# A change to a kernel

A Trainium2 kernel in raw Bass. Each change is traced through the code before it is run; then its result is given, and at the end why.

## The inputs

From the reference program:

~~~python
kernel_name = 'mk_macaron_d1_jaxref_r8_d86179'
_drawn_inputs = setup_inputs
def setup_inputs(seed: int=0):
    np.random.seed(seed)
    _w = jnp.asarray
    def _L0_attn_setup():
        import jax, jax.numpy as jnp
        import numpy as np
        import math
        D_MODEL, D_C, D_R, NH = (128, 128, 32, 16)
        HD = D_MODEL // NH
        B, T = (2, 256)
        def _rope_tables(T, d_R):
            inv_freq = 1.0 / 10000.0 ** (jnp.arange(0, d_R, 2, dtype=jnp.float32) / d_R)
            t = jnp.arange(T, dtype=jnp.float32)
            freqs = jnp.outer(t, inv_freq)
            return (jnp.cos(freqs), jnp.sin(freqs))
        def _rotary_apply(x, cos, sin):
            d = x.shape[-1]
            x1, x2 = (x[..., :d // 2], x[..., d // 2:])
            return jnp.concatenate([x1 * cos - x2 * sin, x2 * cos + x1 * sin], axis=-1)
        key = jax.random.key(seed)
        ks = jax.random.split(key, 8)
        s = lambda fan_in: 1.0 / math.sqrt(fan_in)
        return {'x': jax.random.normal(ks[0], (B, T, D_MODEL), jnp.float32), 'W_kv_down': jax.random.normal(ks[1], (D_MODEL, D_C), jnp.float32) * s(D_MODEL), 'W_k_up': jax.random.normal(ks[2], (D_C, D_MODEL), jnp.float32) * s(D_C), 'W_v_up': jax.random.normal(ks[3], (D_C, D_MODEL), jnp.float32) * s(D_C), 'W_q': jax.random.normal(ks[4], (D_MODEL, D_MODEL), jnp.float32) * s(D_MODEL), 'W_q_rope': jax.random.normal(ks[5], (D_MODEL, D_R), jnp.float32) * s(D_MODEL), 'W_k_rope': jax.random.normal(ks[6], (D_C, D_R), jnp.float32) * s(D_C), 'W_o': jax.random.normal(ks[7], (D_MODEL, D_MODEL), jnp.float32) * s(D_MODEL)}
    _L0_attn_in = _L0_attn_setup()
    def _L0_ffn_setup():
        import jax, jax.numpy as jnp
        import numpy as np
        TOP_K = 8
        NUM_EXPERTS = 32
        CAPACITY = 128
        key = jax.random.key(seed)
        k1, k2, k3, k4 = jax.random.split(key, 4)
        B, S, H, E, F = (2, 128, 128, NUM_EXPERTS, 96)
        return {'hidden_states': jax.random.normal(k1, (B, S, H), dtype=jnp.float32), 'gate_weight': jax.random.normal(k2, (E, H), dtype=jnp.float32) * 0.02, 'gate_up_proj': jax.random.normal(k3, (E, 2 * F, H), dtype=jnp.float32) * 0.02, 'down_proj': jax.random.normal(k4, (E, H, F), dtype=jnp.float32) * 0.02}
    _L0_ffn_in = _L0_ffn_setup()
    _d = {'L0_attn_x': _L0_attn_in['x'], 'L0_attn_W_kv_down': _L0_attn_in['W_kv_down'], 'L0_attn_W_k_up': _L0_attn_in['W_k_up'], 'L0_attn_W_v_up': _L0_attn_in['W_v_up'], 'L0_attn_W_q': _L0_attn_in['W_q'], 'L0_attn_W_q_rope': _L0_attn_in['W_q_rope'], 'L0_attn_W_k_rope': _L0_attn_in['W_k_rope'], 'L0_attn_W_o': _L0_attn_in['W_o'], 'L0_ffn_gate_weight': _L0_ffn_in['gate_weight'], 'L0_ffn_gate_up_proj': _L0_ffn_in['gate_up_proj'], 'L0_ffn_down_proj': _L0_ffn_in['down_proj']}
    _x0 = _d['L0_attn_x']
    _d['L0_attn_x'] = jax.random.normal(jax.random.fold_in(jax.random.key(seed), 1), (2, 1024, 128), dtype=_x0.dtype)
    del _x0
    return _d
def setup_inputs(seed=0):
    import zlib
    import numpy as np
    out = dict(_drawn_inputs(seed))
    spreads = {}
    factors = {'L0_ffn_gate_weight': 8.0, 'L0_ffn_gate_up_proj': 8.0, 'L0_ffn_down_proj': 8.0}
    for name, (base, spread) in spreads.items():
        noise = np.random.default_rng([zlib.crc32(name.encode()), seed]).standard_normal(out[name].shape)
        drawn = base * np.exp(spread * noise) if base else spread * noise
        out[name] = jnp.asarray(drawn.astype(out[name].dtype))
    for name, factor in factors.items():
        out[name] = (out[name] * factor).astype(out[name].dtype)
    return out
~~~

## The kernel

This version passes the check below. Parts that the changes do not touch are left out, as marked.

~~~python
from contextlib import ExitStack
import numpy as np
import concourse.bass as bass
from concourse import mybir
F32 = mybir.dt.float32
F32R = mybir.dt.float32r
BF16 = mybir.dt.bfloat16
ALU = mybir.AluOpType
ACT = mybir.ActivationFunctionType
AX = mybir.AxisListType
P = 128
B, T, D = 2, 1024, 128
N = B * T
NT = N // P
TB = T // P
NH, HD, DR = 16, 8, 32
E, F, TOPK, CAP = 32, 96, 8, 128
CE = 4
NCH = E // CE
BANK = 512
NPAIR = NH // 2
# ... lines 22 to 24 left out
VW = 32
SCALE = 1.0 / float(np.sqrt(HD + DR))
EPS = 1e-5
UNROUTED = 4096.0
MASKED = -1e30
LOWEST = -3e38
TAKEN = -1e38
NG = 4
TG = NT // NG
LEAST = CAP * E // TOPK // P + 1
NEAR = (LEAST + 1) * P
RING = 2
# ... lines 37 to 43 stand in the diff
NS = len(STEPS)
DIAG = [n for n, (j, i) in enumerate(STEPS) if i * P >= j * BANK]
UNITS = []
for jt in range(TB):
    for o in range(0, (jt + 1) * P, BANK):
        w = min(BANK, (jt + 1) * P - o)
        nq = BANK // w if BANK % w == 0 else 1
# ... lines 51 to 72 stand in the diff
ORDER = ((0, 1, 2, 3), YORDER, HORDER)
TORDER = ((0, 1, 2, 3), YORDER, HORDER, HORDER)
WBANK = (6, 7, 2, 3)
LBANK = ((2, 7), (6, 7))
PBANK = ((2, 3), (6, 5))
VALUES = [4 * NC + 2 + 4 * g for g in range(NG)]
NOPES = [(0, 0), (1, 0), (0, 2), (1, 2), (0, 1), (1, 1), (0, 3), (1, 3)]
ASM = [(side, c, h) for side in range(2) for h in range(2) for c in range(N // BANK)]
ASMBANK = ((2, 3, 4, 5), (0, 6, 7, 2), (3, 4, 5, 1), (0, 6, 7, 2))
NB = 6
BYDVE = [3] + [k for k in range(N // BANK, len(ASM)) if k % 4 >= 2]
def asm_outs(k):
    return k + 1 - sum(1 for v in BYDVE if v <= k), sum(1 for v in BYDVE if v <= k)
def build(nc, x_in, w_kv_down, w_k_up, w_v_up, w_q, w_q_rope, w_k_rope, w_o,
# ... lines 87 to 98 left out
    with ctx:
        guT_d = nc.dram_tensor("guT_d", [NCH, P, CE * 2 * F], F32).ap()
        dnT_d = nc.dram_tensor("dnT_d", [NCH, F, CE * D], F32).ap()
        kn_d = nc.dram_tensor("kn_d", [2, NH * HD, N], F32).ap()
        qn_d = nc.dram_tensor("qn_d", [2, NH * HD, N], F32).ap()
        x = sb("x", [P, NT, D])
        xn = sb("xn", [P, NT, D])
        xnT = sb("xnT", [D, N])
        sq = sb("sq", [P, 4, P])
        ident = sq[:, 0, :]
# ... lines 109 to 114 left out
        gate_n = sb("gate_n", [E, D])
        gateT = sb("gateT", [D, E])
# ... lines 117 to 124 left out
        wat = sb("wat", [P, 5, D])
# ... lines 126 to 131 left out
        unit = sb("unit", [P, 1])
# ... lines 133 to 170 left out
        place = [sb(f"place{q}", [P, NEAR], F32R, moe) for q in range(CE)]
# ... lines 172 to 176 left out
        Vst = [sb(f"Vst{p}", [P, NT, 2, VW], F32, att) for p in range(RING)]
        Kst = [[sb(f"Kst{p}{h}", [P, N], F32R, att) for h in range(2)] for p in range(RING)]
        Qst = [[sb(f"Qst{p}{h}", [P, N], F32R, att) for h in range(2)] for p in range(RING)]
        mxh = [sb(f"mxh{o}", [P, 4, TH], F32, att) for o in range(3)]
        mx = sb("mx", [P, 4, TH], F32, att)
        shf = [sb(f"shf{j}", [4 * TH, P], F32R, att) for j in range(HALFQ)]
# ... lines 183 to 197 left out
        probs = [sb(f"probs{p}", [P, 4, BANK], F32, att) for p in range(RING)]
        oS = [sb(f"oS{j}", [P, BANK], F32, att) for j in range(2)]
        att.close()
        attn = xn
        ps = ctx.enter_context(nc.psum_tensor("ps", [P, 8, BANK], F32))
# ... lines 203 to 212 left out
        turned, xnT_ready, logits_done = sem("turned"), sem("xnT_ready"), sem("logits_done")
# ... lines 214 to 230 left out
        nope_stored = [sem(f"nope_stored{u}") for u in range(2 * NC)]
        low_done, lowh_ready, lowl_ready, asm_done, asm_act, asm_dve = (
            sem(n) for n in ("low_done", "lowh_ready", "lowl_ready", "asm_done", "asm_act", "asm_dve"))
        rope_done, ra_ready, rb_ready, rsum_ready, hi_ready, lo_ready = (
            sem(n) for n in ("rope_done", "ra_ready", "rb_ready", "rsum_ready", "hi_ready", "lo_ready"))
        rope_copied, v_done, v_ready, vst_const, vst_ready = (
            sem(n) for n in ("rope_copied", "v_done", "v_ready", "vst_const", "vst_ready"))
        units_stacked, table_const, ones_in = sem("units_stacked"), sem("table_const"), sem("ones_in")
        stage_in = [[sem(f"stage_in{part}{p}") for p in range(RING)] for part in range(2)]
        shift_in = [[sem(f"shift_in{j}{p}") for p in range(RING)] for j in range(HALFQ)]
        mscores_done, mask_const, mx_ready, mx_joined, mx_turned, shf_ready = (
            sem(n) for n in ("mscores_done", "mask_const", "mx_ready", "mx_joined", "mx_turned", "shf_ready"))
        masked = sem("masked")
        scores_done, probs_ready, pv_done, oS_ready, o_turned, oden_ready, attn_ready, wo_done, out_s = (
            sem(n) for n in ("scores_done", "probs_ready", "pv_done", "oS_ready", "o_turned", "oden_ready", "attn_ready",
# ... lines 246 to 252 left out
        def _(e):
            for g in range(NG):
                b, r = g * TG // TB, g * TG % TB
# ... lines 256 to 270 left out
            for n, w in enumerate((w_kv_down, w_k_up, w_v_up, w_q, w_o)):
                e.dma_start(wat[:, n, :], w).then_inc(watt_in, 16)
            e.dma_start(wrope[:, 0, :], w_k_rope).then_inc(watt_in, 16)
            e.dma_start(wrope[:, 1, :], w_q_rope).then_inc(watt_in, 16)
            for c in range(NC):
# ... lines 276 to 281 left out
            for p in range(RING):
                for h in range(2):
                    e.dma_start(raw(Kst[p][h][ROWS:ROWS + 1, :]), onesf[:, :]).then_inc(ones_in, 16)
# ... lines 285 to 291 left out
            def stage_shift(pair, p, j):
                e.wait_ge(shf_ready, 2 * pair + j + 2)
                for h in range(2):
                    e.dma_start(raw(Qst[p][h][ROWS:ROWS + 1, j * B * BANK:(j + 1) * B * BANK]), raw(shf[j][h * B * TH:(h + 1) * B * TH, :])).then_inc(shift_in[j][p], 16)
            def stage_pair(pair, p, part):
                for h in range(2):
                    rows = bass.ds((pair * 2 + h) * HD, HD)
                    cols = slice(part * B * BANK, (part + 1) * B * BANK)
                    mid = ROPE3 + HD
                    e.dma_start(raw(Kst[p][h][mid:ROWS, cols]), kn_d[:, rows, cols]).then_inc(stage_in[part][p], 16)
                    e.dma_start(raw(Qst[p][h][ROPE3:mid + HD, cols]), qn_d[:, rows, cols]).then_inc(stage_in[part][p], 16)
                    e.dma_start(raw(Kst[p][h][ROPE3:mid, cols]), kn_d[0, rows, cols]).then_inc(stage_in[part][p], 16)
                    e.dma_start(raw(Qst[p][h][mid + HD:ROWS, cols]), qn_d[1, rows, cols]).then_inc(stage_in[part][p], 16)
            def pair_step(pair, p, half):
# ... lines 306 to 314 stand in the diff
                if part == 0:
                    stage_shift(0, 0, 0)
                for u in range(part * NC, (part + 1) * NC):
                    e.wait_ge(nope_stored[u], 32)
                stage_pair(1, 1, part)
            stage_shift(0, 0, 1)
            ring_loop(e, pair_step, 0, NPAIR - RING - 1)
            for j in range(HALFQ):
                stage_shift(NPAIR - 1, 1, j)
# ... lines 324 to 327 left out
            for i, g in enumerate(YORDER):
                b, r = g * TG // TB, g * TG % TB
# ... lines 330 to 333 left out
        def _(e):
# ... lines 335 to 340 left out
            e.sem_inc(mx_turned, 1)
            e.sem_inc(attn_ready, 2)
            e.sem_inc(shf_ready, 1)
            e.memset(unit[:, :], 1.0).then_inc(unit_set, 1)
# ... lines 345 to 350 left out
            for part in range(2):
                e.sem_inc(stage_in[part][0], 128)
# ... lines 353 to 369 left out
            half = DR // 2
            e.tensor_copy(wswap[:, :, 0:half], wrope[:, :, half:DR]).then_inc(rope_weights, 1)
            e.tensor_copy(wswap[:, :, half:DR], wrope[:, :, 0:half]).then_inc(rope_weights, 1)
            e.wait_ge(units_stacked, NC)
# ... lines 374 to 383 left out
            for p in range(RING):
                e.memset(Vst[p][:, :, :, HD:VW], 0.0).then_inc(vst_const, 1)
            e.wait_ge(vst_const, RING)
            for p in range(RING):
                e.memset(Vst[p][:, :, :, HD:HD + 1], 1.0).then_inc(vst_const, 1)
            def stage_values(pair, p):
                e.wait_ge(pv_done, NS * (pair + 1))
                e.tensor_copy(Vst[p][:, :, :, 0:HD], V[:, :, bass.ds(pair * 2, 2), :]).then_inc(vst_ready, 1)
            def causal(pair, p):
                for n in DIAG:
                    j, kt = STEPS[n]
                    lo = kt * P - j * BANK
                    for b in range(B):
# ... lines 397 to 403 stand in the diff
                    by_act, by_dve = asm_outs(k)
                    if k in BYDVE:
                        e.wait_ge(asm_dve, by_dve)
                    else:
                        e.wait_ge(asm_act, by_act)
                    st = (Qst, Kst)[side]
                    for to in range(2):
                        e.tensor_copy(st[1][to][0:ROPE3, piece(c)], st[0][0][0:ROPE3, piece(c)]).then_inc(rope_copied, 1)
            for u in range(2 * NC):
# ... lines 413 to 418 left out
            e.wait_ge(v_ready, NG)
            zero = e.to_reg(0.0)
            stage_values(0, 0)
            for pair in range(NPAIR):
                causal(pair, pair % RING)
            e.wait_ge(vst_ready, NPAIR)
            e.wait_ge(wo_done, 1)
            split(1)
        @blk.scalar
        def _(e):
# ... lines 429 to 432 left out
            e.sem_inc(xnT_ready, RING)
            e.wait_ge(unit_set, 1)
            def table_for(f):
                e.activation(spare[:, :], unit[:, :], f)
            table_for(ACT.Sqrt)
# ... lines 438 to 442 left out
            def turned_out(n, i):
                g = TORDER[n][i]
                e.wait_ge(turned, n * NG + i + 1)
                e.activation(xnT[:, g * BANK:(g + 1) * BANK], ps[:, turn_bank(n, i), :], ACT.Copy).then_inc(xnT_ready, 1)
# ... lines 447 to 453 left out
            def first_part(k, i):
# ... lines 455 to 457 left out
                e.activation(xp[:, t, 0, :], xn[:, t, :], ACT.Copy).then_inc(part0, 1)
            def copy_logits(k, i):
                g = ORDER[2 * k][i]
                e.wait_ge(logits_done, k * NG + i + 1)
                e.activation(flat(lg[:, g * TG:(g + 1) * TG, :]), ps[:, LBANK[k][i % RING], g * TG * E:(g + 1) * TG * E], ACT.Copy).then_inc(lg_copied, 1)
            def second_part(k, i):
# ... lines 464 to 466 left out
                e.activation(xp[:, t, 1, :], rem[i][:, :, :], ACT.Copy).then_inc(part1, 1)
            def exps(k):
                e.wait_ge(soft, 2 * (k + 1))
                e.activation(ze[:, :, :], ze[:, :, :], ACT.Exp).then_inc(exp_done, 1)
            def info_high(k):
                e.wait_ge(pr_ready, k + 1)
                e.activation(info[:, 2, :, :], pr[:, :, :], ACT.Copy).then_inc(info_step, 1)
            def info_mid(k):
                e.wait_ge(info_step, 3 * k + 2)
                e.activation(info[:, 3, :, :], wr[:, :, :], ACT.Copy).then_inc(info_step, 1)
            def experts(k):
                def gather_out(c, p):
                    e.wait_ge(gathered, k * NCH + c + 1)
                    e.wait_ge(gu_done, k * NCH + c + 1)
                    e.activation(flat(bufT[p][:, :, :]), ps[:, 0, :], ACT.Copy).then_inc(bufT_ready, 1)
# ... lines 482 to 506 left out
                step(0, 0, first=True)
                ring_loop(e, step, 1, NCH - 2)
                step(NCH - 1, 1, last=True)
                for i, j in enumerate(YORDER):
                    if j >= 1:
                        e.wait_ge(y_closed, k * (NC - 1) + i + 1)
                    else:
                        e.wait_ge(combined, ((k + 1) * NCH + RING) * CE)
                    e.activation(yT[:, j * BANK:(j + 1) * BANK], ps[:, 4 + j, :], ACT.Copy).then_inc(yT_ready, 1)
            def copy_weights(c):
                e.wait_ge(gu_turned, c + 1)
                e.activation(gus[c][:, :, :, :].rearrange("p (g e) s f -> p g (e s f)", g=2), ps[:, 4:6, 0:CE * F], ACT.Copy).then_inc(w_copied, 1)
                e.wait_ge(w_turned, c + 1)
                e.activation(flat(dns[c][:, :, :]), ps[0:F, 6, :], ACT.Copy).then_inc(w_copied, 1)
            root(0, 0)
            e.wait_ge(gate_turned, 1)
            e.activation(gateT[:, :], ps[:, 2, 0:E], ACT.Copy).then_inc(gate_copied, 1)
# ... lines 524 to 530 left out
            table_for(ACT.Exp)
# ... lines 532 to 548 left out
            experts(0)
            e.wait_ge(consts_in, 32)
            for c in range(NC):
                rows = slice(c * DR, (c + 1) * DR)
                e.activation(stacked[rows, :], sq[rows, 0, rows], ACT.Copy).then_inc(units_stacked, 1)
            for g in range(NG):
                root(1, g)
            e.wait_ge(w_stored, 32 * (NCH - RING))
            def compressed(i):
                c = YORDER[i]
# ... lines 559 to 564 stand in the diff
            def rope_high(side):
                e.wait_ge(rsum_ready, side + 1)
                e.activation(rh[side][:, :], ra[side][:, :], ACT.Copy).then_inc(hi_ready, 1)
            def assembled(k):
                side, c, h = ASM[k]
                e.wait_ge(asm_done, k + 1)
                e.activation((Qst, Kst)[side][0][h][0:ROWS, piece(c)], ps[0:ROWS, ASMBANK[k // NC][c], :], ACT.Copy).then_inc(asm_act, 1)
            def nope_whole(u):
                e.wait_ge(nope_done, u + 1)
                if u >= len(nw):
                    e.wait_ge(nl_ready, u - len(nw) + 1)
                e.activation(nw[u % len(nw)][:, :], ps[:, u % NC, :], ACT.Copy).then_inc(nw_ready, 1)
# ... lines 577 to 580 left out
            rope_high(1)
            for k in range(1, len(ASM)):
                if k not in BYDVE:
                    assembled(k)
            for u in range(2 * NC):
                nope_whole(u)
            for g in range(NG):
                e.wait_ge(v_done, g + 1)
                e.activation(V[:, TG * g:TG * (g + 1), :, :].rearrange("p a b c -> p (a b c)"), ps[:, g, :], ACT.Copy).then_inc(v_ready, 1)
# ... lines 590 to 596 stand in the diff
                for n, (j, kt) in enumerate(STEPS):
                    lo = max(0, kt * P - j * BANK)
                    for b in range(B):
                        e.wait_ge(scores_done, pair * 2 * NS + 2 * n + b + 1)
                        if b == 0:
                            e.wait_ge(pv_done, (pair + 2) * NS + n + 1 - RING)
                        e.activation(probs[n % RING][:, 2 * b:2 * b + 2, lo:BANK], ps[:, 2 * b:2 * b + 2, lo:BANK],
# ... lines 604 to 610 stand in the diff
            pair_step(NPAIR - 1, 1, 0)
            table_for(ACT.Sqrt)
            copy_values(NPAIR - 1, 1)
            root(2, 0)
            root(2, 1)
            turned_out(2, 2)
            turned_out(2, 3)
            first_part(1, 0)
            first_part(1, 1)
# ... lines 620 to 624 left out
            table_for(ACT.Exp)
# ... lines 626 to 639 left out
        def _(e):
# ... lines 641 to 645 left out
            def add(n, i):
                if n == 1:
                    e.wait_ge(wo_done, i + 1)
                    g, bank = HORDER[i], WBANK[i]
                else:
                    e.wait_ge(y_turned, (n // 2) * NG + i + 1)
                    g, bank = YORDER[i], i % RING
                e.tensor_tensor(x[:, group(g), :], x[:, group(g), :], ps[:, bank, :].rearrange("p (t d) -> p t d", d=D), ALU.add).then_inc(added, 1)
# ... lines 654 to 668 left out
            def norm(m, i):
# ... lines 670 to 675 left out
                for t in tiles(g):
                    e.tensor_scalar(xn[:, t, :], x[:, t, :], mv[:, t, 0:1], rstd[:, t:t + 1],
                                    ALU.subtract, ALU.mult).then_inc(xn_ready, 1)
# ... lines 679 to 692 left out
            def choice(k, i):
# ... lines 694 to 696 left out
                e.tensor_scalar(rep[:, g, :], rep[:, g, :], TAKEN, UNROUTED, ALU.is_ge, ALU.mult).then_inc(unrouted, 1)
            def pos_of(k, first, last):
                return ps[:, PBANK[k][first > 0], first * TG * E:last * TG * E].rearrange("p (t e) -> p t e", e=E)
            def masked_positions(k, first, last):
                e.wait_ge(unrouted, k * NG + (1 if last == 1 else NG))
                e.wait_ge(pos_done, 2 * k + 1 + (first > 0))
                t = slice(first * TG, last * TG)
                e.tensor_tensor(posm[:, t, :], pos_of(k, first, last), rep[:, t, :], ALU.add).then_inc(posm_ready, 1)
# ... lines 705 to 717 left out
            def weights(k):
# ... lines 719 to 723 left out
                e.scalar_tensor_tensor(out=pr[:, :, :], in0=ze[:, :, 0:E], scalar=0.25, in1=wide_of(rden[:, :]), op0=ALU.mult, op1=ALU.mult).then_inc(pr_ready, 1)
# ... lines 725 to 757 left out
            def half_early():
                for i in range(RING):
                    e.wait_ge(turned, 2 * NG + i + 1)
                    e.tensor_copy(xnT[:, HORDER[i] * BANK:(HORDER[i] + 1) * BANK], ps[:, turn_bank(2, i), :]).then_inc(xnT_ready, 1)
                for i in range(RING):
                    add(1, i)
                for i in range(RING):
                    stat(2, i)
                for i in range(RING):
                    moment(2, i)
                    variance(2, i)
                normalise(NPAIR - 1, 1)
                norm(2, 0)
# ... lines 771 to 807 left out
            def experts(k):
                e.wait_ge(nact_ready, k + 1)
                n = e.value_load(nact[0:1, 0:1], min_val=LEAST, max_val=NT)
                def slots(c, p):
# ... lines 812 to 816 left out
                    e.scalar_tensor_tensor(out=tok[p][:, :], in0=idx[:, :, 1], scalar=float(P), in1=idx[:, :, 0],
                                           op0=ALU.mult, op1=ALU.add).then_inc(slot_step, 1)
# ... lines 819 to 827 left out
                def place_near(c, p):
                    u = k * NCH + c
                    for q in range(CE):
                        e.wait_ge(combined, (u + 1) * CE + q + 1)
                        e.tensor_scalar(place[q][:, :], iota_s[:, 0:NEAR], tok[p][:, q:q + 1], None, ALU.is_equal).then_inc(placed, 1)
                def step(c, p):
# ... lines 834 to 839 left out
                    e.scalar_tensor_tensor(out=flat(ga[:, :, :]), in0=flat(th[:, :, :]), scalar=1.0, in1=ps[0:F, 1, :],
                                           op0=ALU.add, op1=ALU.mult).then_inc(silu_step, 1)
                    e.wait_ge(silu_step, 2 * u + 2)
                    e.tensor_tensor(flat(hT[:, :, :]), flat(ga[:, :, :]), ps[0:F, 2, :], ALU.mult).then_inc(silu_step, 1)
# ... lines 844 to 909 left out
            def rotate(side):
                e.wait_ge(rope_done, side + 1)
                e.tensor_tensor(ra[side][:, :], ps[:, 4 + 2 * side, :], cs[:, 0, :], ALU.mult).then_inc(ra_ready, 1)
                if side:
                    e.wait_ge(rsum_ready, side)
                e.tensor_tensor(rb[:, :], ps[:, 5 + 2 * side, :], cs[:, 1, :], ALU.mult).then_inc(rb_ready, 1)
# ... lines 916 to 924 left out
            e.wait_ge(w_stored, 32 * (NCH - RING))
            e.wait_ge(cs_in, 16 * 2 * NC)
            rotate(0)
            low_rest(0)
            rope_low(0)
            rotate(1)
            low_rest(1)
            rope_low(1)
            for k in BYDVE:
# ... lines 934 to 945 stand in the diff
                        if pair * NU + m >= RING:
                            e.wait_ge(mx_ready, pair * NU + m + 1)
                        e.tensor_tensor_reduce(summed[m % RING][:, 0:w], s, maskf[:, BANK - w:BANK], 1.0, LOWEST,
                                               ALU.add, ALU.max, to).then_inc(mx_ready, 1)
                    else:
                        e.tensor_reduce(to, s.rearrange("p (q k) -> p q k", k=w), AX.X, ALU.max).then_inc(mx_ready, 1)
            def shift(pair, j):
# ... lines 953 to 966 stand in the diff
                for b in range(B):
                    dst = attn[:, b * TB + 4 * j:b * TB + 4 * j + 4, pair * 2 * HD:(pair + 1) * 2 * HD].rearrange("p t (h c) -> p t h c", h=2)
                    ins = e.tensor_tensor(dst, o[:, :, 2 * b:2 * b + 2, 0:HD],
# ... lines 970 to 993 stand in the diff
            experts(1)
            for g in range(NG):
                add(2, g)
        @blk.tensor
        def _(e):
            e.sem_inc(gu_done, RING)
            e.sem_inc(eo_done, RING)
            e.sem_inc(combined, 2 * CE)
            e.sem_inc(mx_ready, RING)
            e.sem_inc(probs_ready, RING)
            e.sem_inc(pv_done, 2 * NS)
            e.sem_inc(oS_ready, 2)
            e.sem_inc(o_turned, 2)
            def idle_work(bank, times):
                for _ in range(times):
                    e.matmul(ps[:, bank, :], zerosb[:, 0:P], zerosb[:, :], start=True, stop=True, skip_group_check=True)
            def turn(n, i, src, idle=0):
                g = TORDER[n][i]
                e.wait_ge(xnT_ready, n * NG + i + 1)
# ... lines 1013 to 1015 left out
                for q in range(TG):
                    ins = e.transpose(ps[:, turn_bank(n, i), q * P:(q + 1) * P], src[:, g * TG + q, :], ident)
# ... lines 1018 to 1025 left out
            def logits(k, i, idle=1):
# ... lines 1027 to 1030 left out
                e.wait_ge(xnT_ready, 3 * k * NG + i + 1 + RING)
                for t in range(g * TG, (g + 1) * TG):
                    ins = e.matmul(ps[:, LBANK[k][i % RING], t * E:(t + 1) * E], xnT[:, t * P:(t + 1) * P], gateT[:, :], start=True, stop=True)
                ins.then_inc(logits_done, 1)
            def turn_weights(c, idle=1):
# ... lines 1036 to 1038 left out
                for q in range(2 * CE):
                    ins = e.transpose(ps[:, 4 + q // CE, (q % CE) * F:(q % CE + 1) * F], wgn[c % WRING][:, q, :], ident[0:F, 0:F])
                ins.then_inc(gu_turned, 1)
                e.wait_ge(w_copied, 2 * c + 2)
                for q in range(CE):
                    ins = e.transpose(ps[0:F, 6, q * D:(q + 1) * D], wdn[c % WRING][:, q, :], ident)
# ... lines 1045 to 1066 left out
            def experts(k):
# ... lines 1068 to 1108 left out
                def turn_sums(i):
                    e.wait_ge(yT_ready, k * NC + i + 1)
# ... lines 1111 to 1205 left out
            e.transpose(ps[:, 2, 0:E], gate_n[:, :], ident[0:E, 0:E]).then_inc(gate_turned, 1)
# ... lines 1207 to 1229 left out
            def compress(i):
                c = YORDER[i]
                e.wait_ge(xnT_ready, NG + i + 1 + RING)
                if i >= RING:
                    e.wait_ge(ckvT_ready, i - 1)
                e.matmul(ps[:, 2 + i % RING, :], wat[:, 0, :], xnT[:, c * BANK:(c + 1) * BANK], start=True, stop=True).then_inc(ckv_done, 1)
# ... lines 1236 to 1249 left out
            def assemble(r):
# ... lines 1251 to 1255 left out
                elif r == 1:
                    e.wait_ge(rsum_ready, 2)
                    e.wait_ge(asm_act, 1)
                elif r == 2:
# ... lines 1260 to 1262 left out
                if r >= 2:
                    by_act, by_dve = asm_outs((r - 1) * NC - 1)
                    e.wait_ge(asm_act, by_act)
                    e.wait_ge(asm_dve, by_dve)
                for table, src, rows in ((choose[:, side, 0, h, :], lh, ROWS), (choose[:, side, 1, h, :], ll, ROWS),
                                         (spread[:, side, 0, :], rh, ROPE3), (spread[:, side, 1, :], rl, ROPE3)):
                    for c in range(NC):
# ... lines 1270 to 1274 left out
            def nope(u):
                side, c = NOPES[u]
                src, w = ((xnT, 3), (ckvT, 1))[side]
                if u >= NC:
                    e.wait_ge(nw_ready, u - NC + 1)
                e.matmul(ps[:, u % NC, :], wat[:, w, :], src[:, c * BANK:(c + 1) * BANK], start=True, stop=True, skip_group_check=True).then_inc(nope_done, 1)
            def values(g):
                e.wait_ge(nw_ready, NC + g + 1)
                for q in range(TG):
                    t = TG * g + q
                    ins = e.matmul(ps[:, g, q * P:(q + 1) * P], ckvT[:, t * P:(t + 1) * P], wat[:, 2, :], start=True, stop=True)
                ins.then_inc(v_done, 1)
            def beside(m):
                if m % 2 == 0 and m // 2 < 2 * NC:
                    nope(m // 2)
                if m in VALUES:
                    values(VALUES.index(m))
            e.wait_ge(xnT_ready, 2 * NG + RING)
            e.wait_ge(ckvT_ready, NC)
            rope(0)
            low(0)
            low(1)
            rope(1)
            for r in range(len(ASM) // NC):
# ... lines 1299 to 1324 stand in the diff
                                 maskQw[:, 2 * P - w:2 * P].unsqueeze(1).broadcast_to([P, nq, w]), start=True, stop=False, skip_group_check=True)
                    for i in range(nq):
                        h, b = (q0 + i) // B, (q0 + i) % B
                        ins = e.matmul(ps[:, bank, i * w:(i + 1) * w], Qst[p][h][0:ROWS, column(b, jt * P):column(b, jt * P) + P],
# ... lines 1329 to 1360 stand in the diff
                    e.wait_ge(probs_ready, pair * 2 * NS + 2 * n + b + 1)
                    for h in range(2):
                        ins = e.matmul(ps[:, 2 * b + h, lo:BANK], Kst[p][h][0:ROWS + 1, column(b, kt * P):column(b, kt * P) + P],
                                       Qst[p][h][0:ROWS + 1, column(b, j * BANK) + lo:column(b, j * BANK) + BANK],
                                       start=True, stop=True, skip_group_check=True)
# ... lines 1366 to 1377 stand in the diff
                    e.wait_ge(probs_ready, pair * 2 * NS + 2 * n + 2 + RING)
# ... lines 1379 to 1411 stand in the diff
                            turn(2, i, attn)
                    if last and n == NS - 2:
# ... lines 1414 to 1423 stand in the diff
            e.wait_ge(attn_ready, 2 * NPAIR + 2)
            for i in range(RING, NG):
                turn(2, i, attn)
            for i in range(RING, NG):
                project_out(i)
            turn(3, 0, xn, 2)
            turn(3, 1, xn, 2)
            logits(1, 0, 1)
            logits(1, 1, 1)
# ... lines 1433 to 1449 left out
    before = (a[:, None] < a[None, :]).astype(np.float32)
# ... lines 1451 to 1462 left out
def kernel(**inputs):
# ... lines 1464 to 1471 left out
    args.append(nc.dram_tensor("out_0", (B, T, D), F32, kind="ExternalOutput").ap())
# ... lines 1473 to 1475 left out
~~~

## The check

Each version is built for the chip and then run in the instruction-level simulator with its race detector on. The run must end, and the outputs must be finite and agree with the reference within bounds. A version can fail by a data race, a semaphore race, a deadlock, NaN or inf, wrong values, a read of memory that it has not written, or a refusal by the build. The simulator fills memory that was never written with NaN and refuses most reads of bytes that still belong to an earlier tile.

## Change 1, to the kernel above

~~~diff
--- before.py
+++ after.py
@@ -37,7 +37,7 @@
 WRING = 4
 STILL = LEAST - 2
 HALFQ = T // BANK
-STEPS = [(0, 0), (0, 1), (1, 0), (0, 2), (1, 1), (0, 3), (1, 2), (1, 3), (1, 7), (1, 6), (1, 5), (1, 4)]
+STEPS = [(0, 0), (0, 1), (0, 2), (0, 3), (1, 0), (1, 1), (1, 2), (1, 3), (1, 7), (1, 6), (1, 5), (1, 4)]
 EARLY = max(n for n, (j, i) in enumerate(STEPS) if j == 0 or i < BANK // P)
 OPENS = [min(n for n, (jj, _) in enumerate(STEPS) if jj == j) for j in range(T // BANK)]
 CLOSES = [max(n for n, (jj, _) in enumerate(STEPS) if jj == j) for j in range(T // BANK)]
@@ -51,22 +51,31 @@
         UNITS += [(jt, o, w, q, nq) for q in range(0, 4, nq)]
 EARLYU = sum(1 for u in UNITS if u[0] < BANK // P)
 NU = len(UNITS)
-TURNED = EARLYU + 1
 def column(b, t):
     return (t // BANK * B + b) * BANK + t % BANK
 def turn_bank(n, i):
     return WBANK[i] if n == 2 and i < RING else i % RING
 def piece(c):
     return slice(column(c // HALFQ, c % HALFQ * BANK), column(c // HALFQ, c % HALFQ * BANK) + BANK)
-def place_of(m):
-    return m if m < TURNED else m + 1
-def unit_at(s):
-    return s if s < TURNED else s - 1
-SHARE = [4, 3, 4, 3, 4, 3, 4, 4, 3, 3, 3, 0]
-LASTU = max(n for n in range(NS) if SHARE[n])
+SHARE = [4, 3, 2, 2, 4, 4, 4, 4, 2, 2, 3, 4]
+AHEAD = SHARE[NS - 1]
 LATE = OPENS[1]
 TH = BANK // P
-BEFORE = [sum(SHARE[:n]) for n in range(NS + 1)]
+BEFORE = [AHEAD + sum(SHARE[:n]) for n in range(NS + 1)]
+LATETURN, OLDOUT, EARLYTURN, NEWOUT = 0, 1, 3, CLOSES[0] + 2
+MBANKS = 3
+def quarter(n, k):
+    return BEFORE[n] + SHARE[n] * k // 4
+TURNPLACES = [quarter(n, 2) for n in (LATETURN, OLDOUT, EARLYTURN, NEWOUT)]
+ROUND = NU + len(TURNPLACES)
+def unit_place(m):
+    return m + sum(1 for v in TURNPLACES if v <= m)
+def turn_place(i):
+    return TURNPLACES[i] + i
+def ring_bank(place):
+    return 7 - place % MBANKS
+def out_bank(pair, j):
+    return ring_bank(turn_place((3, 1)[j])) if pair + 1 + j < NPAIR else 5
 NC = N // BANK
 YORDER = (2, 3, 1, 0)
 HORDER = (0, 2, 1, 3)
@@ -306,9 +315,9 @@
                 stage_shift(pair + 1, 1 - p, 0)
                 e.wait_ge(scores_done, pair * 2 * NS + 2 * EARLY + 2)
                 stage_pair(pair + RING, p, 0)
-                stage_shift(pair + 1, 1 - p, 1)
                 e.wait_ge(scores_done, (pair + 1) * 2 * NS)
                 stage_pair(pair + RING, p, 1)
+                stage_shift(pair + 1, 1 - p, 1)
             for part in range(2):
                 for u in range(part * NC, (part + 1) * NC):
                     store_nope(u)
@@ -397,7 +406,7 @@
                         e.wait_ge(probs_ready, pair * 2 * NS + 2 * n + b + 1 + RING)
                         block = probs[n % RING][:, 2 * b:2 * b + 2, lo:lo + P]
                         e.affine_select(block, block, [[0, 2], [1, P]], ALU.is_ge, zero, base=0, channel_multiplier=-1).then_inc(masked, 1)
-                    if n == DIAG[2] and pair + 1 < NPAIR:
+                    if n == DIAG[3] and pair + 1 < NPAIR:
                         stage_values(pair + 1, 1 - p)
             for k, (side, c, h) in enumerate(ASM):
                 if h == 0:
@@ -559,6 +568,7 @@
                 e.wait_ge(ckv_done, i + 1)
                 e.activation(ckvT[:, c * BANK:(c + 1) * BANK], ps[:, 2 + i % RING, :], ACT.Copy).then_inc(ckvT_ready, 1)
             transposed(1, after=compressed)
+            table_for(ACT.Exp)
             def low_high(side):
                 e.wait_ge(low_done, side + 1)
                 e.activation(lh[side][:, :], ps[:, side, :], ACT.Copy).then_inc(lowh_ready, 1)
@@ -590,7 +600,7 @@
             def copy_values(pair, j):
                 e.wait_ge(pv_done, (pair + 2) * NS + CLOSES[j] + 1)
                 e.wait_ge(o_turned, pair * 2 + j + 1)
-                e.activation(oS[j][:, :], ps[:, 4 + j, :], ACT.Copy).then_inc(oS_ready, 1)
+                e.activation(oS[j][:, :], ps[:, 4, :], ACT.Copy).then_inc(oS_ready, 1)
             def pair_step(pair, p, half, first=False):
                 if first:
                     e.wait_ge(nl_ready, 2 * NC)
@@ -604,7 +614,7 @@
                                      ACT.Exp, scale=SCALE).then_inc(probs_ready, 1)
                     if n == 0 and not first:
                         copy_values(pair - 1, 1)
-                    if n == CLOSES[0] + 2:
+                    if n == CLOSES[0] + 1:
                         copy_values(pair, 0)
             pair_step(0, 0, 0, first=True)
             ring_loop(e, pair_step, 1, NPAIR - 2)
@@ -934,12 +944,10 @@
                 side, c, h = ASM[k]
                 e.wait_ge(asm_done, k + 1)
                 e.tensor_copy((Qst, Kst)[side][0][h][0:ROWS, piece(c)], ps[0:ROWS, ASMBANK[k // NC][c], :]).then_inc(asm_dve, 1)
-            def maxima(pair, first, last, banks=RING):
+            def maxima(pair, first, last):
                 for m in range(first, last):
-                    if m == TURNED:
-                        shift(pair, 0)
                     jt, o, w, q, nq = UNITS[m]
-                    s = ps[:, 7 - place_of(m) % banks, 0:nq * w]
+                    s = ps[:, ring_bank(unit_place(m)), 0:nq * w]
                     to = mxh[0 if jt < TH else 1 + o // BANK][:, q:q + nq, jt % TH]
                     e.wait_ge(mscores_done, pair * NU + m + 1)
                     if nq == 1 and o + w == (jt + 1) * P:
@@ -953,14 +961,14 @@
                 if pair >= 1:
                     e.wait_ge(shift_in[j][(pair - 1) % RING], 32 * ((pair - 1) // RING + 1))
                 e.wait_ge(mx_turned, 2 * pair + j + 2)
-                e.tensor_scalar(shf[j][:, :], ps[0:4 * TH, 7 - j, 0:P], -1.0, None, ALU.mult).then_inc(shf_ready, 1)
+                e.tensor_scalar(shf[j][:, :], ps[0:4 * TH, ring_bank(turn_place((2, 0)[j])), 0:P], -1.0, None, ALU.mult).then_inc(shf_ready, 1)
             def join(pair):
                 e.wait_ge(mx_ready, (pair + 1) * NU + RING)
                 e.tensor_tensor(mx[:, :, :], mxh[1][:, :, :], mxh[2][:, :, :], ALU.max).then_inc(mx_joined, 1)
             def normalise(pair, j):
                 u = pair * 2 + j
                 e.wait_ge(o_turned, u + 3)
-                o = ps[:, 4 + j, :].rearrange("p (t s c) -> p t s c", t=4, s=4)
+                o = ps[:, out_bank(pair, j), :].rearrange("p (t s c) -> p t s c", t=4, s=4)
                 e.wait_ge(attn_ready, u + 2)
                 e.reciprocal(ord_[:, :, :], o[:, :, :, HD]).then_inc(oden_ready, 1)
                 e.wait_ge(oden_ready, u + 1)
@@ -970,24 +978,32 @@
                                           ord_[:, :, 2 * b:2 * b + 2].unsqueeze(3).broadcast_to([P, 4, 2, HD]), ALU.mult)
                 ins.then_inc(attn_ready, 1)
             def attend(pair, first=False, last=False):
-                if not last:
-                    maxima(pair + 1, 0, BEFORE[1])
+                late, old, early, new = TURNPLACES
+                if last:
+                    shift(pair, 1)
+                    normalise(pair - 1, 1)
+                    normalise(pair, 0)
+                    half_early()
+                    return
+                maxima(pair + 1, AHEAD, late)
+                shift(pair, 1)
+                maxima(pair + 1, late, old)
                 if not first:
                     normalise(pair - 1, 1)
-                if last:
-                    normalise(pair, 0)
-                    half_early()
-                else:
-                    turned_at = BEFORE[CLOSES[0] + 3]
-                    maxima(pair + 1, BEFORE[1], turned_at)
-                    normalise(pair, 0)
-                    maxima(pair + 1, turned_at, NU)
-                    join(pair + 1)
-                    shift(pair + 1, 1)
+                maxima(pair + 1, old, early)
+                shift(pair + 1, 0)
+                maxima(pair + 1, early, new)
+                normalise(pair, 0)
+                maxima(pair + 1, new, NU)
+                join(pair + 1)
+                if pair + 2 < NPAIR:
+                    maxima(pair + 2, 0, AHEAD)
             e.wait_ge(mask_const, 2)
-            maxima(0, 0, NU, banks=4)
+            maxima(0, 0, TURNPLACES[2])
+            shift(0, 0)
+            maxima(0, TURNPLACES[2], NU)
             join(0)
-            shift(0, 1)
+            maxima(1, 0, AHEAD)
             for pair in range(NPAIR):
                 attend(pair, first=pair == 0, last=pair == NPAIR - 1)
             route(1)
@@ -1299,26 +1315,38 @@
                 if r == 1:
                     idle_work(0, 5)
                 assemble(r)
-            def maxima(pair, p, half, first, last, banks=RING):
+            def bank_free(pair, place):
+                if place < 0:
+                    pair, place = pair - 1, place + ROUND
+                turns = [turn_place(i) for i in range(len(TURNPLACES))]
+                if pair < 0:
+                    by_act, by_dve = asm_outs(len(ASM) - 1)
+                    e.wait_ge(asm_act, by_act)
+                    e.wait_ge(asm_dve, by_dve)
+                elif place == turns[0] and pair >= 1:
+                    e.wait_ge(shf_ready, 2 * pair + 1)
+                elif place == turns[1] and pair >= 2:
+                    e.wait_ge(attn_ready, 2 * pair)
+                elif place == turns[2]:
+                    e.wait_ge(shf_ready, 2 * pair + 2)
+                elif place == turns[3] and pair >= 1:
+                    e.wait_ge(attn_ready, 2 * pair + 1)
+                elif place in turns:
+                    bank_free(pair, place - MBANKS)
+                else:
+                    e.wait_ge(mx_ready, pair * NU + place - sum(1 for v in turns if v < place) + 1 + RING)
+            def maxima(pair, first, last, with_values=False):
+                p, half = pair % RING, pair // RING
                 for m in range(first, last):
-                    if m == TURNED:
-                        turn_maxima(pair, 0)
                     jt, o, w, q0, nq = UNITS[m]
-                    if m == EARLYU and banks == RING:
+                    if m == 0 and pair == 1:
+                        e.wait_ge(rope_copied, 4 * NC)
+                    if m == 0:
+                        e.wait_ge(stage_in[0][p], 128 * (half + 1))
+                    elif m == EARLYU:
                         e.wait_ge(stage_in[1][p], 128 * (half + 1))
-                    elif m == 0 and banks != RING:
-                        by_act, by_dve = asm_outs(len(ASM) - 1)
-                        e.wait_ge(asm_act, by_act)
-                        e.wait_ge(asm_dve, by_dve)
-                    bank = 7 - place_of(m) % banks
-                    held = place_of(m) - banks
-                    if held == TURNED:
-                        e.wait_ge(shf_ready, 2 * pair + 2)
-                    elif held >= 0:
-                        e.wait_ge(mx_ready, pair * NU + unit_at(held) + 1 + RING)
-                    elif banks == RING:
-                        e.wait_ge(mx_ready, pair * NU + RING)
-                        e.wait_ge(shf_ready, 2 * pair + 1)
+                    bank = ring_bank(unit_place(m))
+                    bank_free(pair, unit_place(m) - MBANKS)
                     covered = nq > 1
                     if covered:
                         e.matmul(ps[:, bank, :].rearrange("p (q k) -> p q k", k=w), identb[:, :],
@@ -1329,32 +1357,19 @@
                                        Kst[p][h][0:ROWS, column(b, o):column(b, o) + w], start=not covered,
                                        stop=True, skip_group_check=True)
                     ins.then_inc(mscores_done, 1)
-                    if banks != RING:
+                    if with_values:
                         beside(m)
             def turn_maxima(pair, j):
+                place = turn_place((2, 0)[j])
                 if j == 0:
                     e.wait_ge(mx_ready, pair * NU + EARLYU + RING)
+                    bank_free(pair, place - MBANKS)
                 else:
                     e.wait_ge(mx_joined, pair + 1)
-                e.transpose(ps[0:4 * TH, 7 - j, 0:P], (mxh[0], mx)[j][:, :, :].rearrange("p q t -> p (q t)"), ident).then_inc(mx_turned, 1)
-            maxima(0, 0, 0, 0, NU, banks=4)
-            turn_maxima(0, 1)
-            e.wait_ge(vst_const, 2 * RING)
-            e.wait_ge(v_ready, NG)
-            e.wait_ge(ones_in, 16 * 2 * RING)
-            def turn_out(pair, j):
-                u = pair * 2 + j
-                e.wait_ge(oS_ready, u + 1 + 2)
-                for q in range(4):
-                    ins = e.transpose(ps[:, 4 + j, q * P:(q + 1) * P], oS[j][:, q * P:(q + 1) * P], ident)
-                ins.then_inc(o_turned, 1)
-            def project_out(i):
-                g = HORDER[i]
-                e.wait_ge(xnT_ready, 2 * NG + i + 1 + RING)
-                for t in range(g * TG, (g + 1) * TG):
-                    ins = e.matmul(ps[:, WBANK[i], (t - g * TG) * D:(t - g * TG + 1) * D], xnT[:, t * P:(t + 1) * P], wat[:, 4, :], start=True, stop=True)
-                ins.then_inc(wo_done, 1)
-            def scores(pair, p, n, unit=None):
+                    bank_free(pair + 1, place - MBANKS)
+                e.transpose(ps[0:4 * TH, ring_bank(place), 0:P], (mxh[0], mx)[j][:, :, :].rearrange("p q t -> p (q t)"), ident).then_inc(mx_turned, 1)
+            def scores(pair, n, unit=None):
+                p = pair % RING
                 j, kt = STEPS[n]
                 lo = max(0, kt * P - j * BANK)
                 for b in range(B):
@@ -1366,12 +1381,43 @@
                         if h == 1:
                             ins.then_inc(scores_done, 1)
                     if unit:
-                        unit(n - 1, b, 4)
-            def pair_step(pair, p, half, first=False, last=False):
+                        unit(n - 1, b)
+            maxima(0, 0, TURNPLACES[2], with_values=True)
+            turn_maxima(0, 0)
+            maxima(0, TURNPLACES[2], NU - 4, with_values=True)
+            e.wait_ge(v_ready, NG)
+            e.wait_ge(ones_in, 16 * 2 * RING)
+            e.wait_ge(shift_in[0][0], 32)
+            scores(0, 0)
+            maxima(0, NU - 4, NU)
+            maxima(1, 0, AHEAD)
+            e.wait_ge(vst_const, 2 * RING)
+            def turn_out(pair, j):
+                u = pair * 2 + j
+                e.wait_ge(oS_ready, u + 1 + 2)
+                if pair + 1 + j < NPAIR:
+                    bank_free(pair + 1 + j, turn_place((3, 1)[j]) - MBANKS)
+                else:
+                    e.wait_ge(shf_ready, 2 * NPAIR + 1)
+                    e.wait_ge(attn_ready, u + 2)
+                for q in range(4):
+                    ins = e.transpose(ps[:, out_bank(pair, j), q * P:(q + 1) * P], oS[j][:, q * P:(q + 1) * P], ident)
+                ins.then_inc(o_turned, 1)
+            def project_out(i):
+                g = HORDER[i]
+                e.wait_ge(xnT_ready, 2 * NG + i + 1 + RING)
+                for t in range(g * TG, (g + 1) * TG):
+                    ins = e.matmul(ps[:, WBANK[i], (t - g * TG) * D:(t - g * TG + 1) * D], xnT[:, t * P:(t + 1) * P], wat[:, 4, :], start=True, stop=True)
+                ins.then_inc(wo_done, 1)
+            def pair_step(pair, first=False, last=False):
+                p, half = pair % RING, pair // RING
                 e.wait_ge(vst_ready, pair + 1)
-                def unit(n, k, of):
+                def unit(n, k):
+                    a, b = quarter(n, k), quarter(n, k + 1)
                     if not last:
-                        maxima(pair + 1, 1 - p, half + p, BEFORE[n] + SHARE[n] * k // of, BEFORE[n] + SHARE[n] * (k + 1) // of)
+                        maxima(pair + 1, a, min(b, NU))
+                    if pair + 2 < NPAIR and b > NU:
+                        maxima(pair + 2, max(a, NU) - NU, b - NU)
                 def weighted(n):
                     j, kt = STEPS[n]
                     lo = max(0, kt * P - j * BANK)
@@ -1379,33 +1425,23 @@
                     if n in DIAG:
                         e.wait_ge(masked, pair * B * len(DIAG) + B * (DIAG.index(n) + 1))
                     if n == OPENS[j]:
-                        e.wait_ge(attn_ready, pair * 2 + j + 1)
+                        e.wait_ge(oS_ready, pair * 2 + j + 2)
                     for q in range(4):
                         b, h = q // 2, q % 2
-                        ins = e.matmul(ps[VW * q:VW * (q + 1), 4 + j, lo:BANK], Vst[p][:, b * TB + kt, h, :], probs[n % RING][:, q, lo:BANK],
+                        ins = e.matmul(ps[VW * q:VW * (q + 1), 4, lo:BANK], Vst[p][:, b * TB + kt, h, :], probs[n % RING][:, q, lo:BANK],
                                        start=(n == OPENS[j]), stop=(n == CLOSES[j]), skip_group_check=True)
                         if q == 3:
                             ins.then_inc(pv_done, 1)
-                    unit(n, 2, 4)
-                    unit(n, 3, 4)
                 for n in range(NS):
-                    if n == 1 and not first:
-                        turn_out(pair - 1, 1)
-                    if n == 0 and not last:
-                        if first:
-                            e.wait_ge(rope_copied, 4 * NC)
-                        e.wait_ge(stage_in[0][1 - p], 128 * (half + p + 1))
                     if n + 1 == LATE:
                         e.wait_ge(shift_in[1][p], 32 * (half + 1))
-                    if n == CLOSES[0] + 3:
-                        turn_out(pair, 0)
                     if n + 1 < NS:
-                        scores(pair, p, n + 1, unit)
+                        scores(pair, n + 1, unit)
                     elif not last:
                         e.wait_ge(shift_in[0][1 - p], 32 * (half + p + 1))
-                        scores(pair + 1, 1 - p, 0)
-                    if n == LASTU + 1 and not last:
-                        turn_maxima(pair + 1, 1)
+                        scores(pair + 1, 0)
+                        unit(n, 0)
+                        unit(n, 1)
                     if last and n == NS - 3:
                         e.wait_ge(attn_ready, 2 * NPAIR + 1)
                         for i in range(RING):
@@ -1414,10 +1450,18 @@
                         for i in range(RING):
                             project_out(i)
                     weighted(n)
-            e.wait_ge(shift_in[0][0], 32)
-            scores(0, 0, 0)
+                    if n == LATETURN:
+                        turn_maxima(pair, 1)
+                    if n == OLDOUT and not first:
+                        turn_out(pair - 1, 1)
+                    if n == EARLYTURN and not last:
+                        turn_maxima(pair + 1, 0)
+                    if n == NEWOUT:
+                        turn_out(pair, 0)
+                    unit(n, 2)
+                    unit(n, 3)
             for pair in range(NPAIR):
-                pair_step(pair, pair % RING, pair // RING, first=pair == 0, last=pair == NPAIR - 1)
+                pair_step(pair, first=pair == 0, last=pair == NPAIR - 1)
             idle_work(0, 6)
             turn_out(NPAIR - 1, 1)
             idle_work(1, 2)
~~~

### Trace

1. The diff, hunk by hunk.
- Constants: `STEPS` is reordered, `SHARE` has new values, and `AHEAD`, `TURNPLACES`, `ROUND`, `unit_place`, `turn_place`, `ring_bank` and `out_bank` give a three-bank ring (7, 6, 5).
- Sync: `stage_shift(pair + 1, 1 - p, 1)` goes after the part 1 staging.
- GpSimd: `stage_values` moves to `DIAG[3]`.
- Scalar: an extra Exp table load; `copy_values` reads bank 4 only and moves to `CLOSES[0] + 1`.
- Vector: `maxima`, `shift`, `normalise` and `attend` follow the ring; `shift(pair, 1)` moves into `attend(pair)`.
- Tensor: `bank_free` replaces the old waits; `maxima`, `turn_maxima`, `scores`, `turn_out`, `pair_step` and the prologue are rewritten. Semaphores: mx_ready, mx_turned, mx_joined, shf_ready, attn_ready, oS_ready, stage_in.

2. The numbers. Units per jt are 1, 2, 4, 4, 5, 6, 8, 8, so EARLYU = 11 and NU = 38. `SHARE` sums to 38 and AHEAD = 4, giving BEFORE = 4, 8, 11, 13, 15, 19, 23, 27, 31, 33, 35, 38, 42. OPENS = [0, 4], CLOSES = [3, 11], EARLY = 7, LATE = 4, DIAG = 0, 1, 2, 3, 8, 9, 10, 11, NEWOUT = 5.
TURNPLACES is 6, 9, 14, 21. The turn places are 6, 10, 16, 24 and ROUND = 42, a multiple of 3, so the ring joins from round to round. Units 0-5 take places 0-5, 6-8 take 7-9, 9-13 take 11-15, 14-20 take 17-23 and 21-37 take 25-41. No place is taken twice.

3. Does `bank_free` wait for the true previous user?
shf_ready starts at 1, so after `shift(pair,0)` it is 2*pair+2 and after `shift(pair,1)` 2*pair+3. Place 6 in round r holds the turn of pair r-1, hence 2r+1; place 16 needs 2r+2. Both agree.
attn_ready starts at 2 and is u+3 after normalise u. Place 10 in round r holds u = 2r-3, so 2r; place 24 holds u = 2r-2, so 2r+1. Both agree. Units wait for `pair * NU + unit + 1 + RING`, which is exactly that unit's reduction. Round 0's empty turn places recurse back one lap through `elif place in turns`.

4. The prologue. Can it stop?
Places 0-2 wait for all `asm_act` and `asm_dve`, which frees banks 5-7 and fills ring slot 0. `stage_in[part][0]` holds 128 from GpSimd's `sem_inc`. Tensor issues units 0-13, then `turn_maxima(0, 0)`, whose `bank_free(0, 13)` wants mx_ready 14, meaning unit 11. Vector does units 0-13 and then `shift(0, 0)`: the same order.
`beside` covers m = 0..33, and the last value group is at m = 30, so all nopes and values are issued. `scores(0, 0)` follows `v_ready`, so banks 0-3 are free. `maxima(1, 0, AHEAD)` waits for `rope_copied` at 16 (eight h = 0 pieces, two copies each) and stage_in[0][1] at 128. The sync queue reaches that staging after `stage_shift(0,0,0)`, for which `shift(0, 0)` suffices. No circle here.

5. A middle pair, say 3. On tensor, `scores(n+1)` carries `unit(n, 0)` and `unit(n, 1)`, then come `weighted(n)`, the turn, and `unit(n, 2)`, `unit(n, 3)`.
LATETURN falls after units 4 and 5 of pair 4; Vector does `maxima(4, 4, 6)` then `shift(3, 1)`. OLDOUT falls after unit 8, EARLYTURN after unit 13, NEWOUT after unit 20. Vector's `attend` splits at the same 6, 9, 14, 21.
`turn_maxima(3, 1)` calls `bank_free(4, 3)`: mx_ready 4*38 + 3 + 1 + 2 = 158, and units 0-3 of pair 4 were reduced by `maxima(pair + 2, 0, AHEAD)` in `attend(2)`. It is met.
Units 38..41 at n = 11 become units 0..3 of pair 5 and wait for `stage_in[0][p]`, staged after 16 of the pair's scores. They use only early columns.

6. Sync order. Is anything overwritten early?
Part 0 staging waits for scores through step EARLY = 7, and steps 8-11 use j = 1 with kt 4-7, all part 1 columns. Part 1 staging waits for all 24 scores. `stage_shift(pair+1, 1-p, 1)` waits for shf_ready 2*pair+5, given early in `attend(pair+1)`, while tensor needs `shift_in[1]` only at n = 3. No block.

7. Bank 4 shared by both halves. For u = 2*pair + j, `weighted` opens on oS_ready u+2. The copy of u-1 leaves oS_ready at u-1+3 = u+2, so the read precedes the overwrite. `copy_values(pair, 0)` after exp n = 4 needs pv_done through step 3, issued without exp 5. That closes through `e.wait_ge(oS_ready, pair * 2 + j + 2)`.

8. The last pair, 7. `pair_step` has `if n == LATETURN: turn_maxima(pair, 1)` with no `last` guard, rightly so, since pair 7's late shift is needed.
Inside, `e.wait_ge(mx_joined, pair + 1)` wants 8, given by `join(7)` in `attend(6)`. Then `bank_free(pair + 1, place - MBANKS)` is `bank_free(8, 3)`. Place 3 is not negative and not in [6, 10, 16, 24], so the last branch runs: `e.wait_ge(mx_ready, pair * NU + place - ... + 1 + RING)` = 8*38 + 3 + 1 + 2 = 310.
Who can raise mx_ready to 310? Tensor seeds it with RING = 2, and Vector adds one for each unit: pairs 0 to 7 give 8*38 = 304, total 306. Units of pair 8 do not exist: tensor's `unit` guards with `if not last` and `pair + 2 < NPAIR`, and Vector's `attend(6)` skips `maxima(8, ...)` by the same test. `attend(7)` calls no `maxima`.
Could a left-out seed add 4? A larger seed would make step 3's exact unit waits pass early, and the printed seed is RING; nothing printed supplies it.

9. What the others do then. Vector in `attend(7)` begins with `shift(pair, 1)`, waiting for mx_turned 2*7 + 1 + 2 = 17. The seed 1 plus sixteen turns makes 17, and the sixteenth is the transpose behind the wait for 310. Tensor stands on Vector, Vector on tensor. `turn_out` for pairs beyond the last round has its own `else` branch with real waits; `turn_maxima` has none.

10. Remaining places, briefly. `out_bank` gives bank 5 for (6,1), (7,0), (7,1), behind `shf_ready` 17 and `attn_ready`, but none is reached. The extra `table_for(ACT.Exp)` writes only `spare` and stays on the scalar queue. `stage_values` at DIAG[3] still waits for pv_done NS*(pair+2), the end of the previous pair. New operands keep the old kinds: matmul and transpose into PSUM, Vector reads from one PSUM bank.

11. Weighing. Pairs 0 to 6 count out cleanly. In pair 7, after `weighted(0)`, the tensor queue waits for mx_ready 310 while at most 306 can ever arrive, on every schedule. No earlier race or wrong count was found. The forecast is a deadlock at `turn_maxima(7, 1)`.

Verdict before the run: it deadlocks (chance of passing: 3 in 100).

### Result

The version deadlocked.

~~~text
DeadlockException: Deadlock detected!
simulate(): machine quiescent with 28 timeline(s) still parked — deadlock:
  core 0 I-1439: parked on SemWait { wait: SyncWait { sync_type: semaphore, id: 231, ant_name: Some("scores_done"), wait_mode: sem_ge_imm, wait_value: Some(173), wait_reg: None }, receive_overhead_ns: 4 }
  core 0 I-348: parked on SemWait { wait: SyncWait { sync_type: semaphore, id: 229, ant_name: Some("shf_ready"), wait_mode: sem_ge_imm, wait_value: Some(17), wait_reg: None }, receive_overhead_ns: 0 }
  core 0 I-3962: parked on SemWait { wait: SyncWait { sync_type: semaphore, id: 228, ant_name: Some("mx_turned"), wait_mode: sem_ge_imm, wait_value: Some(17), wait_reg: None }, receive_overhead_ns: 7 }
  core 0 I-742: parked on SemWait { wait: SyncWait { sync_type: semaphore, id: 232, ant_name: Some("probs_ready"), wait_mode: sem_ge_imm, wait_value: Some(175), wait_reg: None }, receive_overhead_ns: 35 }
[cut]
~~~

## Trying a fix

Steps 8 and 9 found it: Vector's `mx_turned` 17 is the turn held behind `bank_free(8, 3)`, while Sync's `shf_ready` 17 follows that shift. The repair drops only this wait for an absent round; `mx_joined` 8 already covers bank 7's last reader, unit 35 at place 39.

~~~diff
--- before.py
+++ after.py
@@ -1367,5 +1367,6 @@
                 else:
                     e.wait_ge(mx_joined, pair + 1)
-                    bank_free(pair + 1, place - MBANKS)
+                    if pair + 1 < NPAIR:
+                        bank_free(pair + 1, place - MBANKS)
                 e.transpose(ps[0:4 * TH, ring_bank(place), 0:P], (mxh[0], mx)[j][:, :, :].rearrange("p q t -> p (q t)"), ident).then_inc(mx_turned, 1)
             def scores(pair, n, unit=None):
~~~

The sixteenth turn now follows `mx_joined` 8. `join(7)` waits for `mx_ready` 306, so all reductions of pair 7 precede the overwrite of bank 7. `turn_out(6, 1)` can then obtain `shf_ready` 17, and the later outputs in bank 5 count out through `attn_ready` 16 and 17. No real bank owner loses its wait. The remaining risk is a race or wrong value in the tail, which the deadlock kept from running. Chance of passing: 87 in 100.

The patched version passed the check.

The pass confirms that the absent-round wait was the last obstacle and that the tail behind it runs in the simulator; the patched version was not run on a chip. The patch cures the fault, adds no wait and gives up no part of the change, since pairs 0 to 6 keep their `bank_free` wait. The change's other hunks were not tested alone. The printed code shows no second unguarded call for a round past the last.

## Why change 1 failed

A wait for at least a count can end only if the value already there and the increments that can still arrive together reach that count; here the code's arithmetic gives 306 against 310. The printed messages do not show Tensor's own wait, but the waits for `mx_turned` 17 and `shf_ready` 17 and the pass with only that wait guarded bear it out. Before the change, `turn_maxima(pair, 1)` waited for `mx_joined` alone, and `pair_step` called it for `pair + 1` under `not last`, so no wait named a round without units.

A chip would stop too: the Trainium skill's page "Debugging Trainium Hangs" lists an unsatisfiable set of semaphore waits as a usual cause. Not run.

The trace in hindsight. The trace's forecast was right, and steps 8 and 9 decided it. Step 8's doubt about a left-out seed of 4 is settled by the deadlock.

To carry over. When a wait in a loop counts work of a later round, evaluate it in the last rounds too, and compare its value with the total that the semaphore can reach while that wait still holds.
